# Reordered prologue and pair schedule, with PE transpose mode, PE warm-up matmuls and a split load of the LoRA A matrices

A Trainium2 kernel in raw Bass, reviewed for correctness before it was run.

## The reference

~~~python
import numpy as np
import jax
import jax.numpy as jnp
def _softmax(x, axis=-1):
    return jax.nn.softmax(x, axis=axis)
def _gelu(x):
    return jax.nn.gelu(x, approximate=True)
def _silu(x):
    return jax.nn.silu(x)
def _sigmoid(x):
    return jax.nn.sigmoid(x)
def _layernorm(x, axis=-1, eps=1e-05):
    m = jnp.mean(x, axis=axis, keepdims=True)
    v = jnp.var(x, axis=axis, keepdims=True)
    return (x - m) / jnp.sqrt(v + eps)
def _scatter_add(tgt, idx, src, axis=0):
    return tgt.at[idx].add(src)
def _segment_sum(src, seg, n):
    return jax.ops.segment_sum(src, seg, n)
kernel_name = 'mk_cond_resid_d2_seqx_r8_f5f0dd'
def setup_inputs(seed: int=0):
    np.random.seed(seed)
    _w = jnp.asarray
    def _rec_inputs():
        import jax
        import jax.numpy as jnp
        _rk = jax.random.key(seed)
        x = -7.109e-05 + 0.9999 * jax.random.normal(jax.random.fold_in(_rk, 1), (64, 32, 512), jnp.float32)
        _lenS = 32 - jax.random.randint(jax.random.fold_in(_rk, 7), (64,), 0, max(1, 32 // 4) + 1, jnp.int32)
        _lenS2 = 32 - jax.random.randint(jax.random.fold_in(_rk, 8), (64,), 0, max(1, 32 // 4) + 1, jnp.int32)
        itok_B_0_15 = jax.random.randint(jax.random.fold_in(_rk, 11), (64,), 0, 16, jnp.int32)
        itok_B_0_2 = jax.random.randint(jax.random.fold_in(_rk, 12), (64,), 0, 3, jnp.int32)
        return (x, itok_B_0_15, itok_B_0_2)
    x, itok_B_0_15, itok_B_0_2 = _rec_inputs()
    def _L0_cond_setup():
        import jax, jax.numpy as jnp
        import numpy as np
        NUM_CONDITIONS = 16
        IN_CH = 32
        OUT_CH = 32
        B = 64
        T = 512
        key = jax.random.key(seed)
        k_x, k_w, k_c = jax.random.split(key, 3)
        x = jax.random.normal(k_x, (B, IN_CH, T), dtype=jnp.float32)
        bound = float(np.sqrt(6.0 / IN_CH))
        weights = jax.random.uniform(k_w, (NUM_CONDITIONS, IN_CH, OUT_CH), dtype=jnp.float32, minval=-bound, maxval=bound)
        condition = jax.random.randint(k_c, (B,), 0, NUM_CONDITIONS, dtype=jnp.int64)
        return {'x': x, 'weights': weights, 'condition': condition}
    _L0_cond_all = _L0_cond_setup()
    _L0_cond_in = {k: v for k, v in _L0_cond_all.items() if k in ('weights',)}
    del _L0_cond_all
    def _L1_cond_setup():
        import jax, jax.numpy as jnp
        import numpy as np
        B, S, D_IN, D_OUT = (4, 256, 512, 512)
        R, NUM_LABELERS = (32, 5)
        LORA_SCALING = 16 / 32
        key = jax.random.key(seed)
        k1, k2, k3, k4, k5 = jax.random.split(key, 5)
        x = jax.random.normal(k1, (B, S, D_IN), dtype=jnp.float32)
        labeler_index = jax.random.randint(k2, (B,), 0, NUM_LABELERS, dtype=jnp.int64)
        W = jax.random.normal(k3, (D_OUT, D_IN), dtype=jnp.float32) * 0.02
        lora_A = jax.random.normal(k4, (NUM_LABELERS, D_IN, R), dtype=jnp.float32) * 0.02
        lora_B_w = jax.random.normal(k5, (D_OUT, R), dtype=jnp.float32) * 0.02
        return {'x': x, 'labeler_index': labeler_index, 'W': W, 'lora_A': lora_A, 'lora_B_w': lora_B_w}
    _L1_cond_all = _L1_cond_setup()
    _L1_cond_in = {k: v for k, v in _L1_cond_all.items() if k in ('W', 'lora_A', 'lora_B_w')}
    del _L1_cond_all
    return {'x': x, 'itok_B_0_15': itok_B_0_15, 'itok_B_0_2': itok_B_0_2, 'L0_cond_weights': _L0_cond_in['weights'], 'L1_cond_W': _L1_cond_in['W'], 'L1_cond_lora_A': _L1_cond_in['lora_A'], 'L1_cond_lora_B_w': _L1_cond_in['lora_B_w']}
def reference(x, itok_B_0_15, itok_B_0_2, L0_cond_weights, L1_cond_W, L1_cond_lora_A, L1_cond_lora_B_w):
    import jax
    import jax.numpy as jnp
    def _L0_cond_ref(x, weights, condition):
        import jax, jax.numpy as jnp
        import numpy as np
        NUM_CONDITIONS = 16
        IN_CH = 32
        OUT_CH = 32
        B = 64
        T = 512
        W = weights[condition]
        return jnp.einsum('bct,bcd->bdt', x, W)
    def _L1_cond_ref(x, labeler_index, W, lora_A, lora_B_w):
        import jax, jax.numpy as jnp
        import numpy as np
        B, S, D_IN, D_OUT = (4, 256, 512, 512)
        R, NUM_LABELERS = (32, 5)
        LORA_SCALING = 16 / 32
        base = jnp.einsum('bsi,oi->bso', x, W)
        labelers_A = lora_A[labeler_index]
        low = jnp.einsum('bsi,bir->bsr', x, labelers_A)
        delta = jnp.einsum('bsr,or->bso', low, lora_B_w) * LORA_SCALING
        return base + delta
    x = x + _L0_cond_ref(x, L0_cond_weights, itok_B_0_15)
    x = x + _L1_cond_ref(x, itok_B_0_2, L1_cond_W, L1_cond_lora_A, L1_cond_lora_B_w)
    return x
_drawn_inputs = setup_inputs
def setup_inputs(seed=0):
    import zlib
    import numpy as np
    out = dict(_drawn_inputs(seed))
    spreads = {}
    factors = {}
    for name, (base, spread) in spreads.items():
        noise = np.random.default_rng([zlib.crc32(name.encode()), seed]).standard_normal(out[name].shape)
        drawn = base * np.exp(spread * noise) if base else spread * noise
        out[name] = jnp.asarray(drawn.astype(out[name].dtype))
    for name, factor in factors.items():
        out[name] = (out[name] * factor).astype(out[name].dtype)
    return out
~~~

## The kernel before

This version passed the check below.

~~~python
from contextlib import ExitStack
import concourse.bass as bass
from concourse import mybir
F32 = mybir.dt.float32
F32R = mybir.dt.float32r
I32 = mybir.dt.int32
ALU = mybir.AluOpType
COPY = mybir.ActivationFunctionType.Copy
P = 128
def conditioned_lora_kernel(nc, x, cond, label, W0, W, A, Bw, out):
    B, S, T = x.shape
    NL, _, R = A.shape
    O = W.shape[0]
    BT = P // S
    TILES = B // BT
    PAIRS = TILES // 2
    C = T // P
    OC = O // P
    Q = P // R
    ROWS = 2 * P
    LOOPS = PAIRS // 2 - 1
    assert S == R == 32 and NL == Q + 1 and T == O == 512
    x_pair = x.rearrange("(k u b) s t -> k (b s) u t", u=2, b=BT)
    out_pair = out.rearrange("(k u b) s t -> k (b s) u t", u=2, b=BT)
    out_tile = out.rearrange("(k b) s t -> k (b s) t", b=BT)
    W0_rows = W0.rearrange("n c d -> (n c) d")
    with ExitStack() as ctx:
        def sb(name, shape, dt=F32):
            return ctx.enter_context(nc.sbuf_tensor(name, shape, dt))
        def ps(name, shape):
            return ctx.enter_context(nc.psum_tensor(name, shape, F32))
        def sem(name):
            return ctx.enter_context(nc.semaphore(name))
        ident = sb("ident", [P, P])
        fold_id = sb("fold_id", [P, R])
        fold_r = sb("fold_r", [P, Q, R], F32R)
        block = sb("block", [P, BT])
        p_num = sb("p_num", [P, 1])
        group = sb("group", [P, 1])
        row_of = sb("row_of", [P, 1])
        cond_b = sb("cond_b", [P, B], I32)
        label_b = sb("label_b", [P, B], I32)
        w0_row = sb("w0_row", [P, TILES], I32)
        keep = sb("keep", [P, B])
        w_sb = sb("w_sb", [P, OC, T])
        a_sb = sb("a_sb", [P, NL, C, R])
        bw_sb = sb("bw_sb", [P, OC, R])
        bw_rep = sb("bw_rep", [P, OC, Q, R])
        a0_rep = sb("a0_rep", [P, C, Q, R])
        a_diff = sb("a_diff", [P, C, Q, R])
        ad_hi = sb("ad_hi", [P, C, Q, R], F32R)
        ad_lo = sb("ad_lo", [P, C, Q, R], F32R)
        b_stack = sb("b_stack", [P, O], F32R)
        a0_stack = sb("a0_stack", [P, T], F32R)
        m_hi = sb("m_hi", [P, C, O], F32R)
        m_lo = sb("m_lo", [P, C, O], F32R)
        w0_sel = sb("w0_sel", [P, TILES, S])
        x_sb = sb("x_sb", [P, 2, 2, T])
        mix = sb("mix", [P, 2, S])
        diag = sb("diag", [P, 2, 2, BT, S])
        x1_hi = sb("x1_hi", [P, 2, C, ROWS], F32R)
        x1_lo = sb("x1_lo", [P, 2, C, ROWS], F32R)
        kept = sb("kept", [P, ROWS])
        kept_hi = sb("kept_hi", [P, ROWS], F32R)
        kept_lo = sb("kept_lo", [P, ROWS], F32R)
        low_stack = sb("low_stack", [P, ROWS], F32R)
        y_sb = sb("y_sb", [P, TILES, O])
        p_mix = [ps(f"p_mix{i}", [P, C, P]) for i in range(2)]
        p_y = [ps(f"p_y{i}", [P, O]) for i in range(4)]
        p_low = ps("p_low", [P, O])
        p_fold = ps("p_fold", [P, O])
        s_cond_in = sem("s_cond_in")
        s_label_in = sem("s_label_in")
        s_bw_in = sem("s_bw_in")
        s_a0_in = sem("s_a0_in")
        s_a_in = sem("s_a_in")
        s_w_in = [sem(f"s_w_in{i}") for i in range(OC)]
        s_x_in = [sem(f"s_x_in{i}") for i in range(2)]
        s_w0_in = [sem(f"s_w0_in{i}") for i in range(3)]
        s_y_out = sem("s_y_out")
        s_pool = sem("s_pool")
        s_dve = sem("s_dve")
        s_group = sem("s_group")
        s_w0_row = sem("s_w0_row")
        s_rep = sem("s_rep")
        s_diag = sem("s_diag")
        s_adiff = sem("s_adiff")
        s_adhi = sem("s_adhi")
        s_adlo = sem("s_adlo")
        s_bT = sem("s_bT")
        s_aT = sem("s_aT")
        s_bhi = sem("s_bhi")
        s_ahi = sem("s_ahi")
        s_stacks = sem("s_stacks")
        s_m = sem("s_m")
        s_mlo = sem("s_mlo")
        s_bd = sem("s_bd")
        s_mixed = sem("s_mixed")
        s_x1hi = sem("s_x1hi")
        s_x1lo = sem("s_x1lo")
        s_low = sem("s_low")
        s_low_read = sem("s_low_read")
        s_kepthi = sem("s_kepthi")
        s_keptlo = sem("s_keptlo")
        s_fold = sem("s_fold")
        s_foldhi = sem("s_foldhi")
        s_stack = sem("s_stack")
        s_y = sem("s_y")
        s_y_copied = sem("s_y_copied")
        s_last = sem("s_last")
        blk = ctx.enter_context(nc.Block())
        @blk.sync
        def _(sp):
            A_v = A.rearrange("l (c p) r -> p l c r", p=P)
            sp.dma_start(cond_b[:], cond.partition_broadcast(P)).then_inc(s_cond_in, 16)
            for o in range(1, OC):
                sp.dma_start(w_sb[:, o], W[P * o:P * (o + 1), :]).then_inc(s_w_in[o], 16)
            sp.dma_start(a_sb[:, 0], A_v[:, 0]).then_inc(s_a0_in, 16)
            sp.dma_start(x_sb[:, 0], x_pair[0]).then_inc(s_x_in[0], 16)
            sp.dma_start(label_b[:], label.partition_broadcast(P)).then_inc(s_label_in, 16)
            sp.dma_start(a_sb[:, 1:NL], A_v[:, 1:NL]).then_inc(s_a_in, 16)
            sp.wait_ge(s_w0_in[0], 32)
            sp.dma_start(x_sb[:, 1], x_pair[1]).then_inc(s_x_in[1], 16)
            def load(p, slot):
                sp.wait_ge(s_mixed, 2 * p - 2)
                sp.dma_start(x_sb[:, slot], x_pair[p]).then_inc(s_x_in[slot], 16)
            def store(p):
                sp.wait_ge(s_y_copied, C + 2 * p + 2)
                sp.dma_start(out_pair[p], y_sb[:, bass.ds(2 * p, 2)]).then_inc(s_y_out, 16)
            with sp.Fori(0, LOOPS) as g:
                for slot in range(2):
                    load(2 * g + slot + 2, slot)
                    store(2 * g + slot)
            store(PAIRS - 2)
            sp.wait_ge(s_y_copied, C + TILES - 1)
            sp.dma_start(out_tile[TILES - 2], y_sb[:, TILES - 2]).then_inc(s_y_out, 16)
            sp.wait_ge(s_last, 1)
            sp.dma_start(out_tile[TILES - 1], y_sb[:, TILES - 1]).then_inc(s_y_out, 16)
            sp.wait_ge(s_y_out, 16 * (PAIRS + 1))
        @blk.gpsimd
        def _(pool):
            nc.gpsimd.iota(p_num[:], pattern=[[0, 1]], base=0, channel_multiplier=1,
                           allow_small_or_imprecise_dtypes=True).then_inc(s_pool, 1)
            pool.wait_ge(s_pool, 1)
            nc.gpsimd.memset(ident[:], 0.0).then_inc(s_pool, 1)
            pool.wait_ge(s_pool, 2)
            nc.gpsimd.affine_select(out=ident[:], in_=ident[:], compare_op=ALU.not_equal, fill=1.0, base=0,
                                    pattern=[[-1, P]], channel_multiplier=1).then_inc(s_pool, 1)
            pool.wait_ge(s_pool, 3)
            nc.gpsimd.memset(fold_id[:], 0.0).then_inc(s_pool, 1)
            for j in range(Q):
                pool.wait_ge(s_pool, 4 + j)
                nc.gpsimd.affine_select(out=fold_id[:], in_=fold_id[:], compare_op=ALU.not_equal, fill=1.0,
                                        base=-R * j, pattern=[[-1, R]], channel_multiplier=1).then_inc(s_pool, 1)
            pool.wait_ge(s_w0_row, BT)
            for t in range(TILES):
                nc.gpsimd.indirect_dma_start(
                    out=w0_sel[:, t, :], out_offset=None, in_=W0_rows,
                    in_offset=bass.IndirectOffsetOnAxis(ap=w0_row[:, t:t + 1], axis=0),
                ).then_inc(s_w0_in[min(t // 2, 2)], 16)
        @blk.scalar
        def _(act):
            act.dma_start(w_sb[:, 0], W[0:P, :]).then_inc(s_w_in[0], 16)
            act.dma_start(bw_sb[:], Bw.rearrange("(o p) r -> p o r", p=P)).then_inc(s_bw_in, 16)
            def split_x1(t, slot, u):
                act.wait_ge(s_mixed, t + 1)
                nc.scalar.activation(x1_hi[:, slot, :, P * u:P * (u + 1)], p_mix[u][:], COPY).then_inc(s_x1hi, 1)
            act.wait_ge(s_bT, 1)
            nc.scalar.activation(b_stack[:], p_low[:], COPY).then_inc(s_bhi, 1)
            act.wait_ge(s_aT, 1)
            nc.scalar.activation(a0_stack[:], p_fold[:], COPY).then_inc(s_ahi, 1)
            for u in range(2):
                split_x1(u, 0, u)
            act.wait_ge(s_adiff, 1)
            nc.scalar.activation(ad_hi[:], a_diff[:], COPY).then_inc(s_adhi, 1)
            for c in range(C):
                act.wait_ge(s_m, c + 1)
                nc.scalar.activation(m_hi[:, c], p_y[c][:], COPY).then_inc(s_y_copied, 1)
            def pair(p, slot, mixes):
                act.wait_ge(s_low_read, p + 2)
                nc.scalar.activation(kept_hi[:], kept[:], COPY).then_inc(s_kepthi, 1)
                for u in range(2):
                    if mixes:
                        split_x1(2 * p + 2 + u, 1 - slot, u)
                    if u == 0:
                        act.wait_ge(s_fold, p + 1)
                        nc.scalar.activation(low_stack[:], p_fold[:, 0:ROWS], COPY).then_inc(s_foldhi, 1)
                for u in range(2 if mixes else 1):
                    act.wait_ge(s_y, 2 * p + u + 1)
                    nc.scalar.activation(y_sb[:, bass.ds(2 * p + u, 1)],
                                         p_y[2 * slot + u][:].unsqueeze(1), COPY).then_inc(s_y_copied, 1)
            with act.Fori(0, LOOPS) as g:
                for slot in range(2):
                    pair(2 * g + slot, slot, True)
            pair(PAIRS - 2, 0, True)
            pair(PAIRS - 1, 1, False)
        @blk.vector
        def _(dve):
            chain = [0]
            def then_wait(ins):
                chain[0] += 1
                ins.then_inc(s_dve, 1)
                dve.wait_ge(s_dve, chain[0])
            def split_x1(t, slot, u):
                dve.wait_ge(s_x1hi, t + 1)
                cols = slice(P * u, P * (u + 1))
                nc.vector.tensor_tensor(x1_lo[:, slot, :, cols], p_mix[u][:], x1_hi[:, slot, :, cols].bitcast(F32),
                                        ALU.subtract).then_inc(s_x1lo, 1)
            def block_diagonal(w0, slot, link):
                link(nc.vector.tensor_tensor(mix[:], w0, fold_id[:].unsqueeze(1).broadcast_to([P, 2, S]), ALU.add))
                nc.vector.tensor_tensor(diag[:, slot], mix[:].unsqueeze(2).broadcast_to([P, 2, BT, S]),
                                        block[:].unsqueeze(1).unsqueeze(3).broadcast_to([P, 2, BT, S]),
                                        ALU.mult).then_inc(s_bd, 1)
            for j in range(BT):
                nc.vector.memset(group[R * j:R * (j + 1)], float(j)).then_inc(s_group, 1)
            nc.vector.memset(block[:], 0.0).then_inc(s_group, 1)
            dve.wait_ge(s_group, BT + 1)
            for j in range(BT):
                nc.vector.memset(block[R * j:R * (j + 1), j:j + 1], 1.0).then_inc(s_group, 1)
            dve.wait_ge(s_pool, 1)
            then_wait(nc.vector.scalar_tensor_tensor(row_of[:], group[:], -float(R), p_num[:], ALU.mult, ALU.add))
            dve.wait_ge(s_cond_in, 16)
            cond_v = cond_b[:].rearrange("p (k b) -> p b k", b=BT)
            for j in range(BT):
                quad = slice(R * j, R * (j + 1))
                nc.vector.tensor_scalar(w0_row[quad], cond_v[quad, j], float(S), row_of[quad, 0:1],
                                        ALU.mult, ALU.add).then_inc(s_w0_row, 1)
            def add_identity(o):
                dve.wait_ge(s_w_in[o], 16)
                w_diag = w_sb[:, o, P * o:P * (o + 1)]
                nc.vector.tensor_tensor(w_diag, w_diag, ident[:], ALU.add).then_inc(s_diag, 1)
            dve.wait_ge(s_pool, 4 + Q)
            add_identity(0)
            dve.wait_ge(s_bw_in, 16)
            nc.vector.tensor_scalar(bw_rep[:], bw_sb[:].unsqueeze(2).broadcast_to([P, OC, Q, R]), 0.5, None,
                                    ALU.mult).then_inc(s_rep, 1)
            add_identity(1)
            nc.vector.tensor_copy(fold_r[:], fold_id[:].unsqueeze(1).broadcast_to([P, Q, R])).then_inc(s_group, 1)
            add_identity(2)
            dve.wait_ge(s_bhi, 1)
            for j, done in ((1, s_stacks), (3, s_low_read)):
                quad = slice(R * j, R * (j + 1))
                nc.vector.tensor_tensor(b_stack[quad], p_low[quad], b_stack[quad].bitcast(F32),
                                        ALU.subtract).then_inc(done, 1)
            add_identity(3)
            dve.wait_ge(s_a0_in, 16)
            nc.vector.tensor_copy(a0_rep[:], a_sb[:, 0].unsqueeze(2).broadcast_to([P, C, Q, R])).then_inc(s_rep, 1)
            dve.wait_ge(s_group, 2 * BT + 2)
            dve.wait_ge(s_w0_in[0], 32)
            block_diagonal(w0_sel[:, 0:2], 0, then_wait)
            dve.wait_ge(s_ahi, 1)
            nc.vector.tensor_tensor(a0_stack[P // 2:P], p_fold[P // 2:P], a0_stack[P // 2:P].bitcast(F32),
                                    ALU.subtract).then_inc(s_stacks, 1)
            dve.wait_ge(s_a_in, 16)
            nc.vector.tensor_tensor(a_diff[:], a_sb[:, 1:NL].rearrange("p l c r -> p c l r"),
                                    a_sb[:, 0].unsqueeze(2).broadcast_to([P, C, Q, R]),
                                    ALU.subtract).then_inc(s_adiff, 1)
            dve.wait_ge(s_label_in, 16)
            nc.vector.tensor_scalar(keep[:], label_b[:], -1.0, group[:, 0:1], ALU.add,
                                    ALU.is_equal).then_inc(s_group, 1)
            for u in range(2):
                split_x1(u, 0, u)
            dve.wait_ge(s_adhi, 1)
            nc.vector.tensor_tensor(ad_lo[:], a_diff[:], ad_hi[:].bitcast(F32), ALU.subtract).then_inc(s_adlo, 1)
            for c in range(C):
                dve.wait_ge(s_y_copied, c + 1)
                nc.vector.tensor_tensor(m_lo[:, c], p_y[c][:], m_hi[:, c].bitcast(F32),
                                        ALU.subtract).then_inc(s_mlo, 1)
            dve.wait_ge(s_group, 2 * BT + 3)
            dve.wait_ge(s_w0_in[1], 32)
            block_diagonal(w0_sel[:, 2:4], 1, then_wait)
            before_loop = chain[0]
            def pair(p, slot, mixes, splits):
                dve.wait_ge(s_low, p + 1)
                labels = keep[:, bass.ds(2 * BT * p, 2 * BT)].unsqueeze(2).broadcast_to([P, 2 * BT, S])
                nc.vector.tensor_tensor(kept[:].rearrange("p (b s) -> p b s", s=S),
                                        p_low[:, 0:ROWS].rearrange("p (b s) -> p b s", s=S),
                                        labels, ALU.mult).then_inc(s_low_read, 1)
                dve.wait_ge(s_kepthi, p + 1)
                nc.vector.tensor_tensor(kept_lo[:], kept[:], kept_hi[:].bitcast(F32),
                                        ALU.subtract).then_inc(s_keptlo, 1)
                if mixes:
                    split_x1(2 * p + 2, 1 - slot, 0)
                dve.wait_ge(s_foldhi, p + 1)
                nc.vector.tensor_tensor(low_stack[P // 2:P], p_fold[P // 2:P, 0:ROWS],
                                        low_stack[P // 2:P].bitcast(F32), ALU.subtract).then_inc(s_stack, 1)
                if mixes:
                    split_x1(2 * p + 3, 1 - slot, 1)
                if splits:
                    dve.wait_ge(s_w0_in[2], 16 * (TILES - 4))
                    step = [0]
                    def link(ins):
                        step[0] += 1
                        ins.then_inc(s_dve, 1)
                        dve.wait_ge(s_dve, before_loop + p + step[0])
                    block_diagonal(w0_sel[:, bass.ds(2 * p + 4, 2)], slot, link)
            with dve.Fori(0, LOOPS) as g:
                for slot in range(2):
                    pair(2 * g + slot, slot, True, True)
            pair(PAIRS - 2, 0, True, False)
            pair(PAIRS - 1, 1, False, False)
            dve.wait_ge(s_y, TILES)
            nc.vector.tensor_copy(y_sb[:, TILES - 1], p_y[3][:]).then_inc(s_last, 1)
        @blk.tensor
        def _(pe):
            mm = nc.tensor.matmul
            def mix_tile(slot, u):
                for c in range(C):
                    last = mm(p_mix[u][:, c], x_sb[:, slot, u, P * c:P * (c + 1)], diag[:, slot, u],
                              start=(c == 0), stop=(c == C - 1))
                last.then_inc(s_mixed, 1)
            def low_pair(slot):
                for c in range(C):
                    mm(p_low[:, 0:ROWS], ad_hi[:, c], x1_hi[:, slot, c], start=(c == 0), stop=False)
                    mm(p_low[:, 0:ROWS], ad_hi[:, c], x1_lo[:, slot, c], start=False, stop=False)
                    last = mm(p_low[:, 0:ROWS], ad_lo[:, c], x1_hi[:, slot, c], start=False, stop=(c == C - 1))
                last.then_inc(s_low, 1)
            def main_tile(slot, u):
                y = p_y[2 * slot + u]
                rows = slice(P * u, P * (u + 1))
                for c in range(C):
                    pe.wait_ge(s_mlo, c + 1 if slot == u == 0 else C)
                    mm(y[:], x1_hi[:, slot, c, rows], m_hi[:, c], start=(c == 0), stop=False)
                    mm(y[:], x1_hi[:, slot, c, rows], m_lo[:, c], start=False, stop=False)
                    mm(y[:], x1_lo[:, slot, c, rows], m_hi[:, c], start=False, stop=False)
            def fold_pair():
                mm(p_fold[:, 0:ROWS], fold_r[:], kept_hi[:], start=True, stop=False)
                mm(p_fold[:, 0:ROWS], fold_r[:], kept_lo[:], start=False, stop=True).then_inc(s_fold, 1)
            def delta_tile(slot, u):
                mm(p_y[2 * slot + u][:], low_stack[:, P * u:P * (u + 1)], b_stack[:],
                   start=False, stop=True).then_inc(s_y, 1)
            def transpose_w(o):
                pe.wait_ge(s_diag, o + 1)
                for c in range(C):
                    mm(p_y[c][:, P * o:P * (o + 1)], w_sb[:, o, P * c:P * (c + 1)], ident[:],
                       start=(o == 0), stop=False)
            pe.wait_ge(s_pool, 3)
            transpose_w(0)
            pe.wait_ge(s_rep, 1)
            for o in range(OC):
                last = mm(p_low[:, P * o:P * (o + 1)], bw_rep[:, o], ident[:], start=(o == 0), stop=(o == OC - 1))
            last.then_inc(s_bT, 1)
            for o in range(1, OC):
                transpose_w(o)
            pe.wait_ge(s_rep, 2)
            for c in range(C):
                last = mm(p_fold[:, P * c:P * (c + 1)], a0_rep[:, c], ident[:], start=(c == 0), stop=(c == C - 1))
            last.then_inc(s_aT, 1)
            pe.wait_ge(s_bd, 1)
            pe.wait_ge(s_x_in[0], 16)
            mix_tile(0, 0)
            mix_tile(0, 1)
            pe.wait_ge(s_stacks, 2)
            pe.wait_ge(s_low_read, 1)
            for c in range(C):
                mm(p_y[c][:], a0_stack[:, P * c:P * (c + 1)], b_stack[:], start=False, stop=True).then_inc(s_m, 1)
            pe.wait_ge(s_adlo, 1)
            def pair(p, slot, before, landed=None):
                mixes = landed is not None
                pe.wait_ge(s_x1lo, 2 * p + 2)
                pe.wait_ge(s_low_read, p + 1)
                low_pair(slot)
                if mixes:
                    pe.wait_ge(s_bd, p + 2)
                    pe.wait_ge(s_x_in[1 - slot], 16 * landed)
                    mix_tile(1 - slot, 0)
                pe.wait_ge(s_y_copied, C + 2 * before)
                main_tile(slot, 0)
                pe.wait_ge(s_keptlo, p + 1)
                fold_pair()
                if mixes:
                    mix_tile(1 - slot, 1)
                main_tile(slot, 1)
                pe.wait_ge(s_stack, p + 1)
                delta_tile(slot, 0)
                delta_tile(slot, 1)
            with pe.Fori(0, LOOPS) as g:
                for slot in range(2):
                    pair(2 * g + slot, slot, 2 * g, g + 1 + slot)
            pair(PAIRS - 2, 0, PAIRS - 2, PAIRS // 2)
            pair(PAIRS - 1, 1, PAIRS - 2)
_INS = ["x", "itok_B_0_15", "itok_B_0_2", "L0_cond_weights", "L1_cond_W", "L1_cond_lora_A", "L1_cond_lora_B_w"]
def kernel(**inputs):
    import numpy as np
    import concourse.bacc as bacc
    from concourse.bass_utils import run_bass_kernel_spmd
    nc = bacc.Bacc("TRN2", target_bir_lowering=False, num_devices=1)
    arrays, args = {}, []
    for name in _INS:
        a = np.ascontiguousarray(inputs[name])
        arrays[f"in_{name}"] = a
        args.append(nc.dram_tensor(f"in_{name}", a.shape, mybir.dt.from_np(a.dtype), kind="ExternalInput").ap())
    shape = inputs["x"].shape
    out = nc.dram_tensor("out_0", shape, F32, kind="ExternalOutput").ap()
    conditioned_lora_kernel(nc, *args, out)
    r = run_bass_kernel_spmd(nc, [arrays], core_ids=[0])
    return r.results[0]["out_0"]
~~~

## The change

The change shortens the serial start-up and keeps the PE busier. The W, Bw and A0 transposes use the PE's transpose mode, seven throwaway matmuls warm the array, and the A load is split into two DMAs. The merged matrix M = (W+I)^T + A0·B is formed before the first x tiles are mixed, and the second block-diagonal weight is built earlier. In each pair the first mix of the next pair now runs ahead of the low-rank product, guarded by a new wait on `s_x1lo`.

~~~diff
--- before.py
+++ after.py
@@ -17,8 +17,9 @@
     C = T // P
     OC = O // P
     Q = P // R
     ROWS = 2 * P
+    WARM = 7
     LOOPS = PAIRS // 2 - 1
     assert S == R == 32 and NL == Q + 1 and T == O == 512
     x_pair = x.rearrange("(k u b) s t -> k (b s) u t", u=2, b=BT)
     out_pair = out.rearrange("(k u b) s t -> k (b s) u t", u=2, b=BT)
@@ -72,9 +73,9 @@
         s_cond_in = sem("s_cond_in")
         s_label_in = sem("s_label_in")
         s_bw_in = sem("s_bw_in")
         s_a0_in = sem("s_a0_in")
-        s_a_in = sem("s_a_in")
+        s_a_in = [sem(f"s_a_in{i}") for i in range(2)]
         s_w_in = [sem(f"s_w_in{i}") for i in range(OC)]
         s_x_in = [sem(f"s_x_in{i}") for i in range(2)]
         s_w0_in = [sem(f"s_w0_in{i}") for i in range(3)]
         s_y_out = sem("s_y_out")
@@ -117,9 +118,10 @@
                 sp.dma_start(w_sb[:, o], W[P * o:P * (o + 1), :]).then_inc(s_w_in[o], 16)
             sp.dma_start(a_sb[:, 0], A_v[:, 0]).then_inc(s_a0_in, 16)
             sp.dma_start(x_sb[:, 0], x_pair[0]).then_inc(s_x_in[0], 16)
             sp.dma_start(label_b[:], label.partition_broadcast(P)).then_inc(s_label_in, 16)
-            sp.dma_start(a_sb[:, 1:NL], A_v[:, 1:NL]).then_inc(s_a_in, 16)
+            for i, half in enumerate((slice(1, 3), slice(3, NL))):
+                sp.dma_start(a_sb[:, half], A_v[:, half]).then_inc(s_a_in[i], 16)
             sp.wait_ge(s_w0_in[0], 32)
             sp.dma_start(x_sb[:, 1], x_pair[1]).then_inc(s_x_in[1], 16)
             def load(p, slot):
                 sp.wait_ge(s_mixed, 2 * p - 2)
@@ -164,19 +166,23 @@
             act.dma_start(bw_sb[:], Bw.rearrange("(o p) r -> p o r", p=P)).then_inc(s_bw_in, 16)
             def split_x1(t, slot, u):
                 act.wait_ge(s_mixed, t + 1)
                 nc.scalar.activation(x1_hi[:, slot, :, P * u:P * (u + 1)], p_mix[u][:], COPY).then_inc(s_x1hi, 1)
+            def split_m(c):
+                act.wait_ge(s_m, c + 1)
+                nc.scalar.activation(m_hi[:, c], p_y[c][:], COPY).then_inc(s_y_copied, 1)
             act.wait_ge(s_bT, 1)
             nc.scalar.activation(b_stack[:], p_low[:], COPY).then_inc(s_bhi, 1)
             act.wait_ge(s_aT, 1)
             nc.scalar.activation(a0_stack[:], p_fold[:], COPY).then_inc(s_ahi, 1)
-            for u in range(2):
-                split_x1(u, 0, u)
             act.wait_ge(s_adiff, 1)
             nc.scalar.activation(ad_hi[:], a_diff[:], COPY).then_inc(s_adhi, 1)
-            for c in range(C):
-                act.wait_ge(s_m, c + 1)
-                nc.scalar.activation(m_hi[:, c], p_y[c][:], COPY).then_inc(s_y_copied, 1)
+            split_m(0)
+            split_m(1)
+            split_x1(0, 0, 0)
+            split_x1(1, 0, 1)
+            split_m(2)
+            split_m(3)
             def pair(p, slot, mixes):
                 act.wait_ge(s_low_read, p + 2)
                 nc.scalar.activation(kept_hi[:], kept[:], COPY).then_inc(s_kepthi, 1)
                 for u in range(2):
@@ -235,41 +241,46 @@
             nc.vector.tensor_scalar(bw_rep[:], bw_sb[:].unsqueeze(2).broadcast_to([P, OC, Q, R]), 0.5, None,
                                     ALU.mult).then_inc(s_rep, 1)
             add_identity(1)
             nc.vector.tensor_copy(fold_r[:], fold_id[:].unsqueeze(1).broadcast_to([P, Q, R])).then_inc(s_group, 1)
+            dve.wait_ge(s_a0_in, 16)
+            nc.vector.tensor_copy(a0_rep[:], a_sb[:, 0].unsqueeze(2).broadcast_to([P, C, Q, R])).then_inc(s_rep, 1)
             add_identity(2)
+            add_identity(3)
             dve.wait_ge(s_bhi, 1)
             for j, done in ((1, s_stacks), (3, s_low_read)):
                 quad = slice(R * j, R * (j + 1))
                 nc.vector.tensor_tensor(b_stack[quad], p_low[quad], b_stack[quad].bitcast(F32),
                                         ALU.subtract).then_inc(done, 1)
-            add_identity(3)
-            dve.wait_ge(s_a0_in, 16)
-            nc.vector.tensor_copy(a0_rep[:], a_sb[:, 0].unsqueeze(2).broadcast_to([P, C, Q, R])).then_inc(s_rep, 1)
+            dve.wait_ge(s_ahi, 1)
+            nc.vector.tensor_tensor(a0_stack[P // 2:P], p_fold[P // 2:P], a0_stack[P // 2:P].bitcast(F32),
+                                    ALU.subtract).then_inc(s_stacks, 1)
             dve.wait_ge(s_group, 2 * BT + 2)
             dve.wait_ge(s_w0_in[0], 32)
             block_diagonal(w0_sel[:, 0:2], 0, then_wait)
-            dve.wait_ge(s_ahi, 1)
-            nc.vector.tensor_tensor(a0_stack[P // 2:P], p_fold[P // 2:P], a0_stack[P // 2:P].bitcast(F32),
-                                    ALU.subtract).then_inc(s_stacks, 1)
-            dve.wait_ge(s_a_in, 16)
+            for i in range(2):
+                dve.wait_ge(s_a_in[i], 16)
             nc.vector.tensor_tensor(a_diff[:], a_sb[:, 1:NL].rearrange("p l c r -> p c l r"),
                                     a_sb[:, 0].unsqueeze(2).broadcast_to([P, C, Q, R]),
                                     ALU.subtract).then_inc(s_adiff, 1)
             dve.wait_ge(s_label_in, 16)
             nc.vector.tensor_scalar(keep[:], label_b[:], -1.0, group[:, 0:1], ALU.add,
                                     ALU.is_equal).then_inc(s_group, 1)
-            for u in range(2):
-                split_x1(u, 0, u)
+            dve.wait_ge(s_w0_in[1], 32)
+            block_diagonal(w0_sel[:, 2:4], 1, then_wait)
             dve.wait_ge(s_adhi, 1)
             nc.vector.tensor_tensor(ad_lo[:], a_diff[:], ad_hi[:].bitcast(F32), ALU.subtract).then_inc(s_adlo, 1)
-            for c in range(C):
+            def split_m(c):
                 dve.wait_ge(s_y_copied, c + 1)
                 nc.vector.tensor_tensor(m_lo[:, c], p_y[c][:], m_hi[:, c].bitcast(F32),
                                         ALU.subtract).then_inc(s_mlo, 1)
+            split_m(0)
+            split_m(1)
+            split_x1(0, 0, 0)
+            split_x1(1, 0, 1)
+            split_m(2)
+            split_m(3)
             dve.wait_ge(s_group, 2 * BT + 3)
-            dve.wait_ge(s_w0_in[1], 32)
-            block_diagonal(w0_sel[:, 2:4], 1, then_wait)
             before_loop = chain[0]
             def pair(p, slot, mixes, splits):
                 dve.wait_ge(s_low, p + 1)
                 labels = keep[:, bass.ds(2 * BT * p, 2 * BT)].unsqueeze(2).broadcast_to([P, 2 * BT, S])
@@ -331,40 +342,47 @@
                    start=False, stop=True).then_inc(s_y, 1)
             def transpose_w(o):
                 pe.wait_ge(s_diag, o + 1)
                 for c in range(C):
-                    mm(p_y[c][:, P * o:P * (o + 1)], w_sb[:, o, P * c:P * (c + 1)], ident[:],
-                       start=(o == 0), stop=False)
+                    cols = slice(P * o, P * (o + 1))
+                    mm(p_y[c][:, cols], w_sb[:, o, P * c:P * (c + 1)], ident[:], start=(o == 0), stop=False,
+                       is_transpose=True)
             pe.wait_ge(s_pool, 3)
+            for i in range(WARM):
+                mm(p_mix[0][:, 0], ident[:], ident[:], start=True, stop=True)
             transpose_w(0)
             pe.wait_ge(s_rep, 1)
             for o in range(OC):
-                last = mm(p_low[:, P * o:P * (o + 1)], bw_rep[:, o], ident[:], start=(o == 0), stop=(o == OC - 1))
+                last = mm(p_low[:, P * o:P * (o + 1)], bw_rep[:, o], ident[:], start=(o == 0), stop=(o == OC - 1),
+                          is_transpose=True)
             last.then_inc(s_bT, 1)
-            for o in range(1, OC):
-                transpose_w(o)
+            transpose_w(1)
             pe.wait_ge(s_rep, 2)
             for c in range(C):
-                last = mm(p_fold[:, P * c:P * (c + 1)], a0_rep[:, c], ident[:], start=(c == 0), stop=(c == C - 1))
+                last = mm(p_fold[:, P * c:P * (c + 1)], a0_rep[:, c], ident[:], start=(c == 0), stop=(c == C - 1),
+                          is_transpose=True)
             last.then_inc(s_aT, 1)
+            transpose_w(2)
+            transpose_w(3)
+            pe.wait_ge(s_stacks, 2)
+            pe.wait_ge(s_low_read, 1)
+            for c in range(C):
+                mm(p_y[c][:], a0_stack[:, P * c:P * (c + 1)], b_stack[:], start=False, stop=True).then_inc(s_m, 1)
             pe.wait_ge(s_bd, 1)
             pe.wait_ge(s_x_in[0], 16)
             mix_tile(0, 0)
             mix_tile(0, 1)
-            pe.wait_ge(s_stacks, 2)
-            pe.wait_ge(s_low_read, 1)
-            for c in range(C):
-                mm(p_y[c][:], a0_stack[:, P * c:P * (c + 1)], b_stack[:], start=False, stop=True).then_inc(s_m, 1)
-            pe.wait_ge(s_adlo, 1)
             def pair(p, slot, before, landed=None):
                 mixes = landed is not None
+                if mixes:
+                    pe.wait_ge(s_bd, p + 2)
+                    pe.wait_ge(s_x_in[1 - slot], 16 * landed)
+                    pe.wait_ge(s_x1lo, 2 * p + 1)
+                    mix_tile(1 - slot, 0)
+                pe.wait_ge(s_adlo, 1)
                 pe.wait_ge(s_x1lo, 2 * p + 2)
                 pe.wait_ge(s_low_read, p + 1)
                 low_pair(slot)
-                if mixes:
-                    pe.wait_ge(s_bd, p + 2)
-                    pe.wait_ge(s_x_in[1 - slot], 16 * landed)
-                    mix_tile(1 - slot, 0)
                 pe.wait_ge(s_y_copied, C + 2 * before)
                 main_tile(slot, 0)
                 pe.wait_ge(s_keptlo, p + 1)
                 fold_pair()
~~~

## The check

The check is the build for the chip, then a run in the instruction-level simulator with its race detector on. The run must end, and the outputs must be finite and agree with the reference within bounds. The ways it can end:

A. it passes
B. a data race: two accesses to the same memory (SBUF, PSUM or DRAM) that nothing orders, a PSUM bank conflict among them
C. a semaphore race: a wait that different increments can meet, or an increment or clear that is not ordered with a wait and can change what the wait sees
D. deadlock or hang: instructions wait on each other for ever, whether the build finds the cycle, the simulator stops, or the run times out
E. NaN or inf turns up in an output or on the way
F. wrong values: finite, but they differ from the reference by more than the check allows
G. a read of memory that was never written or still holds another tile's data, or an access out of bounds
H. the build refuses the kernel: no space, an operand or instruction that the hardware rules do not allow, or a check of the builder such as low-precision accumulation
I. the chip stops the program with an error

## The review, before the run

**Scratch `mix` (least trusted).** `mix` has one buffer. `block_diagonal(w0_sel[:, 0:2], 0, then_wait)` reads it in its multiply, and `block_diagonal(w0_sel[:, 2:4], 1, then_wait)` overwrites it.
- Formerly `split_x1` stood between the two and ordered them through `s_bd`, PE, `s_mixed`, ACT and `s_x1hi`.
- Now only `a_diff`, `keep` and waits on `s_a_in`, `s_label_in` and `s_w0_in[1]` stand between. None of these depends on `s_bd`.
- What remains is a write-after-read on one in-order engine, two instructions apart. The Trainium skill's VectorE page says the next op starts only when the pipe has emptied, and its measured same-engine hazard is read-after-write.
- The RAW inside each call is still closed by `then_wait` (counts 2 and 3), and `before_loop` is still 3.
- This is safe unless the detector demands a semaphore for same-engine WAR.

**Transpose mode.** `mm(out, data, ident, is_transpose=True)` has data stationary and identity moving, so it computes data.T. All operands and outputs are fp32.
- For `p_y[c]`, `start=(o == 0)` clears the bank. The later column blocks find clear bits and overwrite.
- `a0_stack` × `b_stack` with `start=False` must then add, so the transposes must set the written bits. The skill's PSUM page says an fp32 transpose did set them; the never-accumulate exception covers 1- and 2-byte elements only.
- `p_low` and `p_fold` are only read afterwards, so they do not depend on this.

**Warm-up.** Seven writes go to `p_mix[0][:, 0]` after `s_pool` ≥ 3, when `ident` is complete. Nobody reads them. `mix_tile(0, 0)` restarts the bank with `start` at c=0, on the same engine.

**PE prologue against DVE and ACT.**
- DVE issues `bw_rep`, identity 1, `fold_r`, `a0_rep`, identities 2 and 3, then the `s_bhi` wait. PE needs `s_diag` 1, `s_rep` 1, `s_diag` 2, `s_rep` 2, `s_diag` 3 and 4, then `s_stacks` 2. No cycle.
- Both `s_rep` increments now come from DVE with no wait tied to PE between them. `s_diag` was already used this way in the passing version.
- ACT and DVE both use the order m0, m1, x1(0), x1(1), m2, m3. PE issues all four `s_m` and then both mixes, so each wait is met.

**New pair order.** `mix_tile(1 - slot, 0)` overwrites `p_mix[0]`.
- Its last readers are the ACT and DVE splits of tile 2p. `s_x1lo` ≥ 2p+1 covers DVE directly and ACT through `s_x1hi`.
- `p_mix[1]` is covered by `s_x1lo` ≥ 2p+2 before the second mix.
- `s_bd`: 2 from the prologue plus 6 in the loop gives 8. Pair 6 needs 8.
- `s_x_in[1]` reaches 64 for pair 6, and `s_x1lo` reaches 16 for pair 7.

**Reuse across pairs.**
- `x1_hi`/`x1_lo` of the other slot: ACT rewrites only after `s_low_read` ≥ p+2, which follows `low_pair(p)` and so all of PE pair p−1.
- `diag[:, slot]`: DVE rewrites after `split_x1(2p+2)`, which needs `s_mixed` ≥ 2p+3. Both earlier reads are done by then.
- `x_sb`: `load(p)` waits for `s_mixed` ≥ 2p−2. The counts still match the tile order.
- `p_y[0]`: `main_tile` waits for `s_y_copied` ≥ 4 and `s_mlo` ≥ 1 before its start.
- `p_low` and `p_fold`: `s_low_read` ≥ 1 and `s_stacks` ≥ 2 cover the prologue readers.

**Other reads.**
- `a_diff` waits on both `s_a_in` semaphores, one per DMA. Slices 1:3 and 3:5 cover labels 1 to 4.
- `keep` is still guarded by `s_group` ≥ 11. `fold_r` is covered by `s_group` ≥ 10 on DVE before the `s_keptlo` that PE waits for ahead of `fold_pair`.
- `ad_lo` is now awaited inside `pair`, before `low_pair`.

**Banks and numerics.** PSUM still holds 2+4+1+1 = 8 banks. ACT and DVE read each bank in sequence, and PE writes other banks meanwhile. The hi/lo splits are unchanged and a transpose is exact.

Chances: A 69, B 13, C 3, D 2, E 1, F 5, G 1, H 5, I 1.
Forecast: A.

## The result

The version failed with a data race.

~~~text
RaceCondition: Single-core race (core 0)
WRITE(mix) without proper synchronization with prior op READ(mix) which is DVE instruction #26, but this WRITE is only synchronized with DVE instructions through #25.
Prior Instruction I-379 : DVE TensorTensor wait:S[s_dve]>=2 out=[dt.float32@diag_set:[[512, 128], [1, 256]]] in=[dt.float32@mix_set:[[64, 128], [32, 2], [0, 4], [1, 32]], dt.float32@block_set:[[4, 128], [0, 2], [1, 4], [0, 32]]] op=AluOpType.mult  update:S[s_bd]++1
Current Instruction I-386 : DVE TensorTensor wait:S[s_w0_in1]>=32 out=[dt.float32@mix_set:[[64, 128], [1, 64]]] in=[dt.float32@w0_sel_set+64:[[512, 128], [1, 64]], dt.float32@fold_id_set:[[32, 128], [0, 2], [1, 32]]] op=AluOpType.add  update:S[s_dve]++1
~~~

## The repair

A later version passed the same check. Against the failing version:

~~~diff
--- before.py
+++ after.py
@@ -57,7 +57,7 @@
         m_lo = sb("m_lo", [P, C, O], F32R)
         w0_sel = sb("w0_sel", [P, TILES, S])
         x_sb = sb("x_sb", [P, 2, 2, T])
-        mix = sb("mix", [P, 2, S])
+        mix = sb("mix", [P, 2, 2, S])
         diag = sb("diag", [P, 2, 2, BT, S])
         x1_hi = sb("x1_hi", [P, 2, C, ROWS], F32R)
         x1_lo = sb("x1_lo", [P, 2, C, ROWS], F32R)
@@ -213,8 +213,9 @@
                 nc.vector.tensor_tensor(x1_lo[:, slot, :, cols], p_mix[u][:], x1_hi[:, slot, :, cols].bitcast(F32),
                                         ALU.subtract).then_inc(s_x1lo, 1)
             def block_diagonal(w0, slot, link):
-                link(nc.vector.tensor_tensor(mix[:], w0, fold_id[:].unsqueeze(1).broadcast_to([P, 2, S]), ALU.add))
-                nc.vector.tensor_tensor(diag[:, slot], mix[:].unsqueeze(2).broadcast_to([P, 2, BT, S]),
+                link(nc.vector.tensor_tensor(mix[:, slot], w0, fold_id[:].unsqueeze(1).broadcast_to([P, 2, S]),
+                                             ALU.add))
+                nc.vector.tensor_tensor(diag[:, slot], mix[:, slot].unsqueeze(2).broadcast_to([P, 2, BT, S]),
                                         block[:].unsqueeze(1).unsqueeze(3).broadcast_to([P, 2, BT, S]),
                                         ALU.mult).then_inc(s_bd, 1)
             for j in range(BT):
~~~

## Which parts matter

Each of these was run through the same check:

- only the part of the repair at lines 60 to 60 (from `mix = sb("mix", [P, 2, S])`) of the failing version: was refused by the build ("AssertionError: tensor_tensor free size mismatch: AP[0] has 128 elements per partition, AP[1] has 64 elements per partition /   line 413, in kernel: conditioned_lora_kernel(nc, *args, out) /   line 203, in conditioned_lora_kernel: @blk.vector")
- only the part of the repair at lines 216 to 217 (from `link(nc.vector.tensor_tensor(mix[:], w0, fold_id[:].unsqueeze(1).broad`) of the failing version: was refused by the build ("AssertionError: tensor_tensor free size mismatch: AP[0] has 32 elements per partition, AP[1] has 64 elements per partition /   line 414, in kernel: conditioned_lora_kernel(nc, *args, out) /   line 203, in conditioned_lora_kernel: @blk.vector")

## Why

**The fault.** `mix` is one scratch tile, `sb("mix", [P, 2, S])`, used by every call of `block_diagonal`. Each call adds into `mix`, waits for that add through `then_wait` or `link`, and then multiplies from `mix` into `diag[:, slot]`. The multiply increments `s_bd`, but DVE never waits on `s_bd` itself.

The change moved `block_diagonal(w0_sel[:, 2:4], 1, then_wait)` up, ahead of both `split_x1` calls. The second add then overwrites `mix` while nothing shows that the first multiply has finished reading it.

**The tool's numbers.** The DVE instructions, waits left out, count as follows:
- four `group` memsets and one `block` memset: 1 to 5;
- four `block` memsets: 6 to 9;
- `row_of`: 10;
- four `w0_row`: 11 to 14;
- identity 0, `bw_rep`, identity 1, `fold_r`, `a0_rep`, identities 2 and 3: 15 to 21;
- two `b_stack`: 22 and 23;
- `a0_stack`: 24;
- first add into `mix`: 25;
- first multiply: 26.

The first add raises `s_dve` to 2, because `row_of` had raised it to 1. The multiply carries `wait:S[s_dve]>=2`. That wait proves the add, #25, and nothing later.

Between the multiply and the second add, DVE waits only on `s_a_in[0]`, `s_a_in[1]`, `s_label_in` and `s_w0_in[1]`. All are incremented by DMAs. The gathers behind `s_w0_in[1]` start after `pool.wait_ge(s_w0_row, BT)`, which reaches back only to #14. So the second add is "only synchronized with DVE instructions through #25", one short of the reader #26. The hazard is a write after a read on one engine.

**Why the earlier version passed.** There `split_x1(0, 0, 0)` stood between the two calls. It waits on `s_x1hi`; ACT had waited on `s_mixed`, and PE on `s_bd` ≥ 1. That chain covered the first multiply.

The loop keeps such a chain. In pair p, `split_x1(2p+2)` depends on PE's `pe.wait_ge(s_bd, p + 2)`, which covers the multiply before that pair's add. Only the two prologue calls lost their order.

**The repair.** It gives `mix` a slot dimension, `sb("mix", [P, 2, 2, S])`, and both instructions use `mix[:, slot]`. The prologue calls use slots 0 and 1, so they no longer touch the same bytes. In the loop, a slot returns two calls later, and the chain above already covers that distance. The conflict itself is removed, so this is a cure.

Both parts are needed together. Enlarging the tile alone was refused with "AP[0] has 128 elements per partition, AP[1] has 64". Indexing the old tile alone was refused with "AP[0] has 32 elements per partition, AP[1] has 64". These refusals are about shapes and say nothing further about the race. No line of the repair is unrelated.

A smaller alternative would be `dve.wait_ge(s_bd, 1)` before the second prologue call (not run). It would keep one buffer at the price of a wait.

**Not settled.** The repaired version passed with the transpose mode, the warm-up matmuls, the split load and the new PE order all in place, so none of these fails this check. The runs do not show whether a later spot in the DVE stream, such as just after `dve.wait_ge(s_adhi, 1)`, would have sufficed for the moved call.

## On a chip

Harm on a chip looks unlikely. The Trainium skill's VectorE page says that the next op waits for the pipe to empty, but also that an op that is not held starts earlier; here the `a_diff` and `keep` instructions stand between the read and the overwrite. Between two instructions, that page measures stale data only for read-after-write, where one intervening DVE op removed it; write-after-read is not measured there, so this is an inference.

## The review in hindsight

The review named the right place as least trusted. It listed the lost chain correctly and saw that none of the remaining waits depends on `s_bd`. It then let the case go: "This is safe unless the detector demands a semaphore for same-engine WAR." It gave B only 13 and forecast A.

The step that went wrong was answering a question about the race detector with an argument about the engine's pipe. Whether the detector credits DVE program order was assumed, not checked.

The code pointed the other way. `dve.wait_ge(s_group, BT + 1)` stands between two sets of DVE memsets on `block`, a write after a write on one engine. The reuse of `kept` is a DVE write after a DVE read, and it is ordered through `s_keptlo`, PE and `s_low`. Code that passed under this detector thus carried semaphore order even within DVE, and the new `mix` reuse was an exception to it.

The counts in the rest of the review hold, and the repaired version passed with those parts unchanged.

## What to carry to other kernels

When instructions of one engine are reordered, list every single-buffered scratch tile they share, and for each overwrite find the semaphore wait that proves the last read finished. Program order on the same engine did not satisfy the race detector here, even with two instructions between. A chain that runs through other engines can be the only order between two uses, so moving a call across the wait at its end removes that order without touching the buffer's own lines. Here, giving the scratch the same slot index as its consumer removed the conflict between the two prologue calls, with the allocation and every use changed together; each later reuse of a slot must still be checked for its own wait.
